# A change to a kernel

A Trainium2 kernel in raw Bass. Each change is traced through the code before it is run; then its result is given, and at the end why.

## The inputs

From the reference program:

~~~python
kernel_name = 'mk_decoder_preln_d2_seqx_r4_9524b0'
~~~

The reference program's inputs, by name, type and shape:

~~~text
x: float32 [2, 1024, 256]
ctx_1024: float32 [2, 64, 256]
mask_1x1xSxS2_bk0: bool [1, 1, 1024, 64]
mask_Bx1x1xS2_bf1: bool [2, 1, 1, 64]
L0_attn_Wq: float32 [256, 256]
L0_attn_Wk: float32 [256, 256]
L0_attn_Wv: float32 [256, 256]
L0_attn_Wo: float32 [256, 256]
L0_attn_quadrant_weights: float32 [4]
L0_xattn_Wq: float32 [256, 256]
L0_xattn_bq: float32 [256]
L0_xattn_Wk: float32 [256, 256]
L0_xattn_bk: float32 [256]
L0_xattn_Wv: float32 [256, 256]
L0_xattn_bv: float32 [256]
L0_xattn_Wo: float32 [256, 256]
L0_xattn_bo: float32 [256]
L0_ffn_router_weight: float32 [8, 256]
L0_ffn_ff_pre_act_weight: float32 [8, 1024, 256]
L0_ffn_gate_weight: float32 [8, 1024, 256]
L0_ffn_ff_post_act_weight: float32 [8, 256, 1024]
L1_attn_WQ: float32 [16, 16, 256]
L1_attn_WK: float32 [16, 16, 256]
L1_attn_WV: float32 [16, 16, 256]
L1_attn_WO: float32 [256, 256]
L1_attn_gamma: float32 [256]
L1_attn_beta: float32 [256]
L1_xattn_Wq: float32 [256, 256]
L1_xattn_bq: float32 [256]
L1_xattn_Wk: float32 [256, 256]
L1_xattn_bk: float32 [256]
L1_xattn_Wv: float32 [256, 256]
L1_xattn_bv: float32 [256]
L1_xattn_Wo: float32 [256, 256]
L1_xattn_bo: float32 [256]
L1_ffn_gate_w: float32 [256, 8]
L1_ffn_gate_b: float32 [8]
L1_ffn_w1: float32 [8, 256, 1024]
L1_ffn_b1: float32 [8, 1024]
L1_ffn_w2: float32 [8, 1024, 256]
L1_ffn_b2: float32 [8, 256]
~~~

## The kernel

This version passes the check below. Parts that the changes do not touch are left out, as marked.

~~~python
from contextlib import ExitStack, contextmanager
import numpy as np
import concourse.bass as bass
from concourse import mybir
F32 = mybir.dt.float32
BF16 = mybir.dt.bfloat16
I32 = mybir.dt.int32
U32 = mybir.dt.uint32
U8 = mybir.dt.uint8
ALU = mybir.AluOpType
ACT = mybir.ActivationFunctionType
AX = mybir.AxisListType
P = 128
B, S, D, H, DH = 2, 1024, 256, 16, 16
# ... lines 15 to 19 left out
TB = S // P
# ... lines 21 to 28 left out
    def __init__(self, sem, per=1):
        self.sem, self.per, self.base = sem, per, LAG * per
    def upto(self, step, n=None):
        return self.base + self.per * step + (self.per if n is None else n)
class Chain:
    def __init__(self, eng, sem):
        self.eng, self.sem, self.n, self.loop = eng, sem, 0, None
# ... lines 36 to 41 left out
    def fori(self, count, k):
        with self.eng.Fori(0, count) as i:
            self.loop, self.k, before = i, k, self.n
            yield i
            assert self.n - before == k, f"{self.n - before} links in the body, not {k}"
        self.loop, self.n = None, before + count * k
def decoder(nc, x_in, ctxT, mask0, mask1, w, out):
    ctx = ExitStack()
    with ctx:
# ... lines 51 to 61 left out
        ps = ctx.enter_context(nc.psum_tensor("ps", [P, 8, 512], F32))
# ... lines 63 to 96 left out
        nochoice = float(1 << 20)
        desc = sb("desc", [P, E])
        first = sb("first", [P, E])
# ... lines 100 to 111 left out
        keys = Ct[:].rearrange("p t e -> p (t e)").rearrange("p (e t) -> p e t", t=NT)
        Kp = sb("Kp", [P, NT, E])
        tk = sb("tk", [P, 8, NT])
        top = [sb(f"top{k}", [P, NT]) for k in range(2)]
        gw_all = sb("gw", [P, 2, NT])
        gw = [gw_all[:, k, :] for k in range(2)]
        cand = sb("cand", [P, 3, E], I32)
        c24 = sb("c24", [P, 2, 4, E])
        c24b = sb("c24b", [P, 3, E], BF16)
        c8 = sb("c8", [P, E])
        c8b = sb("c8b", [P, E], BF16)
        slot = sb("slot", [P, 2, NT])
        slot_i = sb("slot_i", [P, 3, 2, NT], I32)
        lo_b = sb("lo_b", [P, 2, NT], BF16)
        hi_b = sb("hi_b", [P, 2, NT], BF16)
        gate3 = sb("gate3", [P, 3, 2, NT], BF16)
        gate_r = sb("gate_r", [P, 2, NT])
        iota_b = sb("iota_b", [P, P], BF16)
        tiles_b = sb("tiles_b", [P, NY], BF16)
        tile_of = sb("tile_of", [P, NT, NY], BF16)
        row_no = sb("row_no", [P, 1])
        spare = sb("spare", [P, NY])
        row1 = sb("row1", [P, NY])
        take = sb("take", [P, NY], U32)
        put = sb("put", [P, NY], U32)
        gates = sb("gates", [P, NY])
        before_e = sb("before_e", [P, E, E])
        tile_no = sb("tile_no", [P, NX])
        m3 = sb("m3", [P, E, E])
        n8 = sb("n8", [P, E])
        n8i = sb("n8i", [P, E], I32)
        base8 = sb("base8", [P, E])
        ex = sb("ex", [P, NX, E])
        exf = sb("exf", [P, NX])
        exi = sb("exi", [P, NX], I32)
        chain_dve = sem("chain_dve")
        chain_act = sem("chain_act")
        chain_pool = sem("chain_pool")
        barrier = sem("barrier")
        loaded = sem("loaded")
        x_part = [sem(f"x_part{q}") for q in range(4)]
        w_part = sem("w_part")
        stored = sem("stored")
        P_all = wide[:, 0:12288].bitcast(BF16).rearrange("p (b a m s) -> p b a m s", b=B, a=3, m=4)
        sa = ExitStack()
        ctx.enter_context(sa)
        def sbA(name, shape, dt=F32):
            return sa.enter_context(nc.sbuf_tensor(name, shape, dt))
        V_all = sbA("V_all", [P, B, H, TB, 32])
        QS = sbA("QS", [P, 4, S], BF16)
        turns_of_use = sbA("turns_of_use", [P, 4096])
        wqA, wkA, wkE, wvA = (turns_of_use[:, i * KC * D:(i + 1) * KC * D].rearrange("p (k d) -> p k d", k=KC)
                              for i in range(4))
        rest = turns_of_use[:, 2048:4096].rearrange("p (s m q) -> p s m q", s=2, m=4)
        PT = [m.rearrange("p (q s) -> p q s", q=8) for m in (turns_of_use[:], wide[:, 12288:16384])]
        qwB = sbA("qwB", [P, 4])
        qsm = sbA("qsm", [P, 4, 4])
        KS = sbA("KS", [P, 4, S], BF16)
        VS = sbA("VS", [P, 4, TB, 32])
        Osb = sbA("Osb", [P, 256])
        mx = sbA("mx", [P, 2, TB])
        mleft = sbA("mleft", [P, 2, TB])
        mpart = sbA("mpart", [P, 2, 3, TB], BF16)
        mrow = sbA("mrow", [24, 2, P], BF16)
        rec = sbA("rec", [P, 2, 4])
        EB = [(4, 5, 7)[i % 3] for i in range(63)] + [5]
        back_to = lambda i: next(d for d in range(1, 64) if EB[(i - d) % 64] == EB[i])
        TWO_ONES = float(np.array(0x3F803F80, np.uint32).view(np.float32))
        a_xn = sig("a_xn")
        a_tr = sig("a_tr")
        a_xt = sig("a_xt")
        a_qk = sig("a_qk")
        a_v = sig("a_v")
        a_p1 = sig("a_p1")
        a_r = sig("a_r")
        a_p2 = sig("a_p2")
        a_p3 = sig("a_p3")
        a_vs = sig("a_vs")
        a_fi = sig("a_fi")
        a_fa = sig("a_fa")
        h_ld = [sig(f"h_ld{s}", 13 * 16) for s in range(4)]
        h_mr = [sig(f"h_mr{s}", 16) for s in range(4)]
        h_s = sig("h_s", 8)
        h_rm = sig("h_rm", 8)
        h_mp = sig("h_mp")
        h_mt = sig("h_mt")
        h_mc = sig("h_mc")
        h_st = sig("h_st", 16)
        h_e = sig("h_e", 16)
        h_pv = sig("h_pv", 8)
        h_ev = sig("h_ev")
        h_fin = sig("h_fin")
        h_no = sig("h_no")
        sa.close()
        sx = ExitStack()
        ctx.enter_context(sx)
        def sbX(name, shape, dt=F32):
            return sx.enter_context(nc.sbuf_tensor(name, shape, dt))
        bq4 = sbX("bq4", [P, KC])
        kc = sbX("kc", [P, KC, B * SC])
        vd = sbX("vd", [P, B, D])
        hmask4 = sbX("hmask4", [P, 4])
        Kbd = sbX("Kbd", [P, B, KC, 4, SC])
        Vbd = sbX("Vbd", [P, B, D])
        ones_bd = sbX("ones_bd", [P, KC, 8, KC, 2])
        mask_no = sbX("mask_no", [P, TB, SC], U8)
        fill0 = sbX("fill0", [P, 1])
        mask1_u8 = sbX("mask1_u8", [P, B, SC], U8)
        mask1_f = sbX("mask1_f", [P, B, SC])
        oT1 = sbX("oT1", [P, KC, 2 * P])
        oT = sbX("oT", [P, KC, 2 * P])
        qT = sbX("qT", [P, KC, 2 * P])
        zt = sbX("zt", [P, 2 * P])
        rt = sbX("rt", [P, 8, 4])
        rz = sbX("rz", [P, 512])
        pr = sbX("pr", [P, 2, H, SC])
        mxx = sbX("mxx", [P, 2, H])
        prT = sbX("prT", [P, HG, 2 * P])
        x_ld = sem("x_ld")
        x_m1 = sem("x_m1")
        x_ctx = sig("x_ctx", 2)
        x_cr = sig("x_cr")
        x_ta, x_oa, x_wa, x_ra = sig("x_ta"), sig("x_oa"), sig("x_wa"), sig("x_ra")
        x_fia, x_fa, x_fid, x_fd, x_bo = sig("x_fia"), sig("x_fa"), sig("x_fid"), sig("x_fd"), sig("x_bo")
        x_xn, x_tb, x_xt, x_q, x_qe = sig("x_xn"), sig("x_tb"), sig("x_xt"), sig("x_q"), sig("x_qe")
        x_s, x_sm, x_e = sig("x_s", 2), sig("x_sm", 2), sig("x_e", 2)
        x_pt, x_pe = sig("x_pt", 4), sig("x_pe", 4)
        x_av, x_no, x_wo, x_rb = sig("x_av"), sig("x_no"), sig("x_wo"), sig("x_rb")
        x_xn2, x_td, x_xt2, x_lg, x_lo = sig("x_xn2"), sig("x_td"), sig("x_xt2"), sig("x_lg"), sig("x_lo")
        sg_ = ExitStack()
        ctx.enter_context(sg_)
        def sbG(name, shape, dt=F32):
            return sg_.enter_context(nc.sbuf_tensor(name, shape, dt))
        rows_of = [dram(f"rows_of{n}", [B * S, D]) for n in range(2)]
        sums_of = [dram(f"sums_of{n}", [B * S + NY * P, D]) for n in range(2)]
# ... lines 247 to 268 left out
        def behind(*shape):
            n = int(np.prod(shape))
# ... lines 271 to 365 left out
        q_sub, q_exp, v_set, ones_set, a_w = (sem(n) for n in ("q_sub", "q_exp", "v_set", "ones_set", "a_w"))
# ... lines 367 to 403 left out
        def norm_rows(v, out_, t):
            return v.tensor_scalar(out_, xr[:, bass.ds(t, 1), :].rearrange("p a d -> p (a d)"),
                                   mv[:, bass.ds(t, 1), 0:1].rearrange("p a b -> p (a b)"),
                                   nv[:, 0, bass.ds(t, 1)], ALU.subtract, ALU.mult)
# ... lines 408 to 412 left out
        def rsqrt(v, c, n4, var, eps):
            y, a, e, g = (n4[:, i] for i in range(4))
            c(v.tensor_scalar(e, var, float(eps), None, ALU.add))
            c(v.tensor_scalar(a.bitcast(I32), e.bitcast(I32), 1, None, ALU.logical_shift_right))
            c(v.tensor_scalar(y.bitcast(I32), a.bitcast(I32), -1.0, float(0x5F3759DF), ALU.mult, ALU.add))
# ... lines 418 to 476 left out
        def act_cross(act, c, layer):
# ... lines 478 to 492 left out
            def queries(U):
                act.wait_ge(x_q.sem, x_q.upto(U))
                act.wait_ge(x_s.sem, x_s.upto(U - 1))
                for m in range(KC):
                    ins = act.activation(qT[:, m, :], ps[:, TURN, m * 256:m * 256 + 256], ACT.Identity,
                                         bias=bq4[:, m:m + 1], scale=float(DH) ** -0.5)
# ... lines 499 to 537 left out
        def dve_set_up(v, c, layer):
            v.wait_ge(x_ld, X_LOADS[layer])
            c(v.tensor_scalar(bq4[:], bq[:], float(DH) ** -0.5, None, ALU.mult))
# ... lines 541 to 573 left out
        def dve_cross(v, c, layer, scale_last=None, add_last=None, last_head=None):
            S2 = ps[:, 0:2, :].rearrange("p r (h k) -> p (r h) k", k=SC)
            def softmax(u, U, j, between=None):
# ... lines 577 to 587 left out
                v.tensor_tensor(pr[:, j, :, :], S2, mxx[:, j, :].unsqueeze(2).to_broadcast([P, H, SC]),
                                ALU.subtract).then_inc(x_sm.sem, 1)
# ... lines 590 to 643 left out
        def finish_factors(pool, c, t0, t1, done):
# ... lines 645 to 648 left out
            pool.tensor_tensor(nmr[:, cols], zeros[:, 0:1].to_broadcast([P, n]), nv[:, 3, cols], ALU.subtract)\
# ... lines 650 to 670 left out
        def pe_turn(pe, rows, done, bank=TURN):
# ... lines 672 to 715 left out
        def dve_first_rows(v, c):
            for sl in range(4):
                v.wait_ge(h_ld[sl].sem, h_ld[sl].upto(B * H // 4 - 1))
# ... lines 719 to 727 left out
        def dve_first_queries(v):
# ... lines 729 to 735 left out
            for m in range(KC):
                ins = v.tensor_scalar(qT[:, m, :], ps[:, FORE, m * 256:m * 256 + 256], float(DH) ** -0.5,
# ... lines 738 to 765 left out
        def pe_cross(pe, layer, left=None):
# ... lines 767 to 796 left out
            def weigh(u, U):
                pe.wait_ge(x_pe.sem, x_pe.upto(U))
                pe.wait_ge(x_no.sem, x_no.upto(U - 1))
                pe.wait_ge(x_rb.sem, x_rb.upto(U - 1))
                for m in range(KC):
                    for g in range(4):
                        blk = 4 * (g // 2) + 2 * m + g % 2
                        pe.matmul(ps[32 * g:32 * g + 32, SUM, 0:2 * P],
                                  ones_bd[:, m, :, :, :].rearrange("p r n e -> p (r n e)"), prT[:, blk, :],
                                  start=(m == 0), stop=(m == KC - 1))
                for m in range(KC):
                    for g in range(4):
                        blk = 4 * (g // 2) + 2 * m + g % 2
                        f = m * P + 32 * g
                        ins = pe.matmul(ps[32 * g:32 * g + 32, OUT, m * 256:m * 256 + 256], Vbd[:, u // 4, f:f + 32],
                                        prT[:, blk, :], start=True, stop=True)
                ins.then_inc(x_av.sem, 1)
            for i in range(-2, NP + 3):
# ... lines 815 to 830 left out
                if here(i - 1):
                    weigh(i - 1, U - 1)
# ... lines 833 to 864 left out
        def dve_top2(v, c, layer):
# ... lines 866 to 868 left out
            v.tensor_tensor(pe_[:], lg[:], bc(t2(0)), ALU.subtract).then_inc(r_sub, 1)
# ... lines 870 to 902 left out
        def dve_route0(v, c):
# ... lines 904 to 932 left out
            c(v.tensor_scalar(c8[:], ps[:, 1, 0:E], -1.0, float(CAP), ALU.mult, ALU.add))
# ... lines 934 to 940 left out
            c(v.tensor_tensor(Ct[:], y, be(first[:]), ALU.add))
# ... lines 942 to 970 left out
        def dve_ids(v, c, layer, meanwhile):
# ... lines 972 to 986 left out
            v.tensor_scalar(row1[:], parts[1], float(P), None, ALU.mult)
# ... lines 988 to 993 left out
        def split_gates(v, c):
            c(v.tensor_copy(gate3[:, 0, :, :], gw_all[:]))
            c(v.tensor_tensor(gate_r[:], gw_all[:], gate3[:, 0, :, :], ALU.subtract))
            c(v.tensor_copy(gate3[:, 1, :, :], gate_r[:]))
            c(v.tensor_tensor(gate_r[:], gate_r[:], gate3[:, 1, :, :], ALU.subtract))
# ... lines 999 to 1132 left out
        def pe_experts0(pe):
# ... lines 1134 to 1144 left out
            def hidden(e, s, first=False):
                pe.wait_ge(f_w[s].sem, f_w[s].upto(e // 2))
                pe.wait_ge(f_te.sem, f_te.upto(e, 2) if first else f_te.upto(e))
                for q in range(16):
                    if first and q == 1:
                        pe_gates(pe, STEPS + 5)
                        turn(e, s, FIRST, 5)
                    if first and q == 8:
# ... lines 1153 to 1169 left out
            def expert(e, s, last=False, first=False):
                hidden(e, s, first)
# ... lines 1172 to 1178 left out
            expert(0, 0, first=True)
# ... lines 1180 to 1214 left out
        def dve_experts0(v, c):
            with c.fori(E // 2, 0) as i:
# ... lines 1217 to 1229 left out
        def dve_route1(v, c):
# ... lines 1231 to 1238 left out
            c(v.tensor_scalar(n8[:], ps[:, 1, 0:E], float(P - 1), None, ALU.add))
# ... lines 1240 to 1245 left out
            c(v.tensor_scalar(base8[:], base8[:], float(P), None, ALU.mult))
# ... lines 1247 to 1250 left out
            def tile_experts():
# ... lines 1252 to 1254 left out
                c(v.tensor_scalar(exf[:], exf[:], float(E - 1), None, ALU.min))
# ... lines 1256 to 1333 left out
        def dve_experts1(v, c):
# ... lines 1335 to 1353 left out
            with c.fori(NX // 2 - 1, 6) as i:
# ... lines 1355 to 1372 left out
        def pe_retention(pe):
# ... lines 1374 to 1396 left out
            def scores(t):
                for m in range(KC):
                    made = (e_x0, e_x1)[m]
                    pe.wait_ge(made.sem, made.upto(t))
                    pe.wait_ge(e_m.sem, e_m.upto(t - 1))
                    if m == 0:
                        pe.wait_ge(e_st.sem, e_st.upto(t - 1))
                        pe.wait_ge(e_gv.sem, e_gv.upto(t - 1, 1))
                    for r in range(4):
                        rows = slice(32 * r, 32 * r + 32)
                        ins = pe.matmul(ps[:, 4 + r, m * 256:m * 256 + 256], qkT[rows, KC + m, :],
                                        qbd[rows, m, :, :].rearrange("p h q -> p (h q)"), start=True, stop=True)
                ins.then_inc(e_s.sem, 1)
            def weigh(t):
                alone = t % TB == 0
                pe.wait_ge(e_rs.sem, e_rs.upto(t - 2))
                pe.wait_ge(e_sq.sem, e_sq.upto(t - 1))
                pe.wait_ge(e_vc.sem, e_vc.upto(t))
                if not alone:
                    pe.wait_ge(e_st.sem, e_st.upto(t - 1))
                    for m in range(KC):
                        pe.matmul(ps[:, 3, m * P:m * P + P], State[:, m, :], qkT[:, m, :], start=(m == 0), stop=False)
                for m in range(KC):
                    pe.wait_ge(e_m.sem, e_m.upto(t, m + 1))
                    for e in range(2):
                        for g in range(4):
                            ins = pe.matmul(ps[32 * g:32 * g + 32, 3, m * P:m * P + P],
                                            spaced[:, t % 2, 4 * m + g, 2 * e:2 * e + 2, :].rearrange("p a d -> p (a d)"),
                                            wS[:, m, 2 * g + e, :], start=alone and m == e == 0,
                                            stop=(m == KC - 1 and e == 1))
                ins.then_inc(e_av.sem, 1)
# ... lines 1428 to 1448 left out
            for i in range(-2, NT):
                if i == 0:
                    keep_going(pe, 6, TURN)
                if on(i):
                    scores(i)
                if on(i + 1):
                    project(i + 1)
                if on(i):
                    weigh(i)
# ... lines 1458 to 1513 left out
        def dve_retention(v, c):
# ... lines 1515 to 1525 left out
            def rotated(t):
# ... lines 1527 to 1536 left out
                v.tensor_tensor(rot[:, :, :, 0], rot[:, :, :, 0], hf[:, :, :, 0], ALU.subtract).then_inc(e_ro.sem, 1)
# ... lines 1538 to 1557 left out
            def variances(t):
# ... lines 1559 to 1561 left out
                v.tensor_scalar(gnv[:, 1, :].rearrange("p (c n) -> p c n", n=4),
                                gsum[:].rearrange("p (c r) -> p c r", r=32)[:, :, 0:4], float(DH * LN_EPS),
# ... lines 1564 to 1674 left out
        def _(sp):
# ... lines 1676 to 1680 left out
                sp.dma_start(dst, src).then_inc(w_part, 16)
            for q in range(1, 4):
                sp.dma_start(xr[:, 4 * q:4 * q + 4, :], xv[:, 4 * q:4 * q + 4, :]).then_inc(x_part[q], 16)
            load(sp, desc[:], w["c_desc"])
            load(sp, first[:], w["c_first"])
            load(sp, bits[:], w["c_bits"])
            load(sp, lowf[:], w["c_lower"])
            load(sp, before_e[:], w["c_before"])
            load(sp, tile_no[:], w["c_tiles"])
            def fetch(n, sl, parts=(0, 1, 2)):
                b, m, r = n // H, (n % H) // HG, (n % HG) * DH
                if n % H == 0 and 0 in parts:
                    for done in (a_p1, a_p2, a_p3, a_vs):
                        sp.wait_ge(done.sem, done.upto(4 * b + 3))
                for part in parts:
                    count, row = ((3, 0), (2, 48), (1, 80))[part]
                    for k in range(count):
                        to = slice(row + k * DH, row + k * DH + DH)
                        sp.dma_start(QS[to, sl, :], P_all[r:r + DH, b, part, m, :]).then_inc(h_ld[sl].sem, 16)
                        sp.dma_start(KS[to, sl, :], P_all[r:r + DH, b, k, 2 + m, :]).then_inc(h_ld[sl].sem, 16)
                if 2 in parts:
                    sp.dma_start(VS[:, sl, :, :], V_all[:, b, n % H, :, :]).then_inc(h_ld[sl].sem, 16)
            def rows(n, sl):
                sp.wait_ge(h_mc.sem, h_mc.upto(n))
                sp.dma_start(QS[96:99, sl, :], mrow[:, sl % 2, :]).then_inc(h_mr[sl].sem, 16)
            sp.wait_ge(v_set, 1)
            for n in range(3):
                fetch(n, n)
            sp.wait_ge(ones_set, 1)
            rows(0, 0)
            def head(n, hh, last=False):
                if not last or hh < 1:
                    sp.wait_ge(h_pv.sem, h_pv.upto(n - 1))
                    fetch(n + 3, (hh + 3) % 4, (0, 2))
                if not last or hh < 3:
                    rows(n + 1, (hh + 1) % 4)
                if not last or hh < 1:
                    fetch(n + 3, (hh + 3) % 4, (1,))
            for n in range(B * H - 4):
                head(n, n % 4)
                if 4 <= n < 12:
                    sp_cross_weights(sp, 0, n - 4, 8)
            for hh in range(4):
                head(B * H - 4 + hh, hh, True)
                if hh == 2:
                    for sl in range(4):
                        sp.wait_ge(h_ld[sl].sem, h_ld[sl].upto(B * H // 4 - 1))
                sp_weights0(sp, hh // 2, hh // 2, (range(0, 2), range(2, 3))[hh % 2])
            sp.wait_ge(h_no.sem, h_no.upto(B * H - 1))
            sp_retention(sp)
            sp_rows(sp, 0)
            meet(sp, 2)
            sp_cross_weights(sp, 1)
            sp_experts0(sp)
            sp.wait_ge(e_rs.sem, e_rs.upto(NT - 1))
            sp_output_weights(sp)
            sp_rows(sp, 1)
            meet(sp, 4)
            sp_experts1(sp)
            finish(sp)
        @block.gpsimd
        def _(pool):
            c = Chain(pool, chain_pool)
            c(pool.memset(zeros[:], 0.0))
            c(pool.memset(onesb[:], 1.0))
            c(pool.memset(root[:], -0.5))
            c(pool.memset(eps[:], LN_EPS))
            pool.memset(KS[96:99, :, :].rearrange("p n s -> p (n s)").bitcast(F32), TWO_ONES).then_inc(ones_set, 1)
            pool.wait_ge(ones_set, 1)
            pool.iota(iota_b[:], pattern=[[1, P]], base=0, channel_multiplier=0, allow_small_or_imprecise_dtypes=True)
            pool.iota(tiles_b[:], pattern=[[1, NY]], base=0, channel_multiplier=0, allow_small_or_imprecise_dtypes=True)
            pool.iota(tile_of[:], pattern=[[1, NT], [0, NY]], base=0, channel_multiplier=0,
                      allow_small_or_imprecise_dtypes=True)
            pool.iota(row_no[:], pattern=[[0, 1]], base=1, channel_multiplier=1, allow_small_or_imprecise_dtypes=True)
            pool.iota(spare[:], pattern=[[P, NY]], base=B * S + 1, channel_multiplier=1,
                      allow_small_or_imprecise_dtypes=True).then_inc(r_iota, 1)
            for s in sigs[0:OWN_SIGS]:
                pool.sem_inc(s.sem, LAG * s.per)
            for n in range(2):
                pool.wait_ge(a_fi.sem, a_fi.upto(n))
                finish_factors(pool, c, 2 * n, 2 * n + 2, a_fa)
            pool.wait_ge(a_w, 1)
            beside = V_all[:].rearrange("p b h t c -> p (b h t) c")
            pool.memset(beside[:, :, DH:DH + 1], 1.0)
            for q in range(16):
                ins = pool.memset(beside[:, 16 * q:16 * q + 16, DH + 1:32], 0.0)
            ins.then_inc(v_set, 1)
            pool.wait_ge(v_set, 1)
            def split_max(n, s):
                pool.wait_ge(h_rm.sem, h_rm.upto(n))
                pool.wait_ge(h_mt.sem, h_mt.upto(n - 2))
                none = zeros[:, 0:1].to_broadcast([P, TB])
                c(pool.tensor_tensor(mpart[:, s, 0, :], none, mx[:, s, :], ALU.subtract))
                c(pool.tensor_tensor(mleft[:, 0, :], mx[:, s, :], mpart[:, s, 0, :], ALU.add))
                c(pool.tensor_tensor(mpart[:, s, 1, :], none, mleft[:, 0, :], ALU.subtract))
                c(pool.tensor_tensor(mleft[:, 1, :], mleft[:, 0, :], mpart[:, s, 1, :], ALU.add))
                pool.tensor_tensor(mpart[:, s, 2, :], none, mleft[:, 1, :], ALU.subtract).then_inc(h_mp.sem, 1)
            with c.fori(B * H // 2, 2 * 4) as i:
                for s in range(2):
                    split_max(2 * i + s, s)
            pool_first_rows(pool, c)
            pool_cross(pool, c, 0)
            meet(pool, 2)
            pool_experts0(pool)
            follow(pool, 3)
            pool_retention(pool, c)
            pool_cross(pool, c, 1)
            meet(pool, 4)
            pool_experts1(pool)
        @block.scalar
        def _(act):
            c = Chain(act, chain_act)
            for s in sigs[OWN_SIGS:]:
                act.sem_inc(s.sem, LAG * s.per)
            act.wait_ge(q_sub, 1)
            act.activation(qsm[:, 2, :], qsm[:, 1, :], ACT.Exp).then_inc(q_exp, 1)
            act.wait_ge(a_fa.sem, a_fa.upto(1))
            act.wait_ge(a_xn.sem, a_xn.upto(0))
            act_rows(act, 1, xn[:, 1, :, :], a_xn)
            def turned(u):
                act.wait_ge(a_tr.sem, a_tr.upto(u))
                act.wait_ge(a_v.sem, a_v.upto(u - 2))
                act.copy(xT[:, u % 2, :, :], ps[:, u % 2, :].rearrange("p (k q) -> p k q", k=KC))\
                   .then_inc(a_xt.sem, 1)
            def qk_of(u, part):
                return P_all[:, u // 4, part, :, (u % 4) * 256:(u % 4) * 256 + 256]
            turned(0)
            for u in range(NP):
                s = u % 2
                if u + 1 < NP:
                    turned(u + 1)
                act.wait_ge(a_qk.sem, a_qk.upto(u))
                act.copy(qk_of(u, 0), ps[:, 2 + 2 * s:4 + 2 * s, :].rearrange("p m (n q) -> p (m n) q", n=2))\
                   .then_inc(a_p1.sem, 1)
                act.wait_ge(a_v.sem, a_v.upto(u))
                t0 = (u % 4) * 2
                act.copy(V_all[:, u // 4, :, t0:t0 + 2, 0:DH].rearrange("p h j d -> p j h d"),
                         ps[:, 6 + s, :].rearrange("p (j h d) -> p j h d", j=2, h=H))\
                   .then_inc(a_vs.sem, 1)
                act.wait_ge(a_r.sem, a_r.upto(u))
                act.copy(qk_of(u, 1), rest[:, s, :, :]).then_inc(a_p2.sem, 1)
            def exps(n, hh, q0, q1):
                for q in range(q0, q1):
                    act.wait_ge(h_st.sem, h_st.upto(n, q + 1))
                    act.wait_ge(h_pv.sem, h_pv.upto(n - 1, q // 2 + 1))
                    act.activation(PT[q // 8][:, q % 8, :], ps[:, EB[16 * hh + q], :], ACT.Exp).then_inc(h_e.sem, 1)
            def evac(n):
                act.wait_ge(h_pv.sem, h_pv.upto(n))
                act.wait_ge(h_fin.sem, h_fin.upto(n - 1))
                act.copy(Osb[:], ps[:, 6, 0:256]).then_inc(h_ev.sem, 1)
            def head(n, hh, first=False):
                exps(n, hh, 0, 3)
                if not first:
                    evac(n - 1)
                exps(n, hh, 3, 16)
            act.wait_ge(a_p3.sem, a_p3.upto(NP - 1))
            for n in range(4):
                head(n, n, n == 0)
            with act.Fori(1, B * H // 4) as i:
                for hh in range(4):
                    head(4 * i + hh, hh)
            evac(B * H - 1)
            act_cross(act, c, 0)
            meet(act, 2)
# ... lines 1845 to 1858 left out
        def _(v):
# ... lines 1860 to 1869 left out
                c(row_stats(v, t, 2))
                begin_factors(v, t, t + 2, a_fi)
            v.wait_ge(a_fa.sem, a_fa.upto(0))
            ln_rows(v, 0, 0, a_xn, a_tr)
            v.wait_ge(w_part, W_LOADS)
            c(v.tensor_reduce(qsm[:, 0, 0:1], qwB[:], AX.X, ALU.max))
            v.tensor_scalar(qsm[:, 1, :], qwB[:], qsm[:, 0, 0:1], None, ALU.subtract).then_inc(q_sub, 1)
            v.wait_ge(q_exp, 1)
            c(v.tensor_reduce(qsm[:, 0, 0:1], qsm[:, 2, :], AX.X, ALU.add))
            c(v.reciprocal(qsm[:, 0, 1:2], qsm[:, 0, 0:1]))
            c(v.tensor_scalar(qsm[:, 3, :], qsm[:, 2, :], qsm[:, 0, 1:2], float((DH // 2) ** -0.5),
                              ALU.mult, ALU.mult))
            half = lambda m, e: m.rearrange("p k (h e d) -> p (k h) e d", h=H, e=2)[:, :, e, :]
            for e in range(2):
                c(v.tensor_scalar(half(wkE, e), half(wkA, 0), qsm[:, 3, 2 * e:2 * e + 1], None, ALU.mult))
                ins = v.scalar_tensor_tensor(out=half(wkE, e), in0=half(wkA, 1),
                                             scalar=qsm[:, 3, 2 * e + 1:2 * e + 2], in1=half(wkE, e),
                                             op0=ALU.mult, op1=ALU.add)
            ins.then_inc(a_w, 1)
            def qk_of(u, part):
                return P_all[:, u // 4, part, :, (u % 4) * 256:(u % 4) * 256 + 256]
            def qk_rest(u, s):
                v.wait_ge(a_p1.sem, a_p1.upto(u))
                v.wait_ge(a_p3.sem, a_p3.upto(u - 2))
                v.tensor_tensor(rest[:, s, :, :],
                                ps[:, 2 + 2 * s:4 + 2 * s, :].rearrange("p m (n q) -> p (m n) q", n=2),
                                qk_of(u, 0), ALU.subtract).then_inc(a_r.sem, 1)
            def qk_last(u, s):
                v.wait_ge(a_p2.sem, a_p2.upto(u))
                v.tensor_tensor(qk_of(u, 2), rest[:, s, :, :], qk_of(u, 1), ALU.subtract).then_inc(a_p3.sem, 1)
            c(v.tensor_copy(identb[:], ident[:]))
            factors_of(1, 2)
            v.wait_ge(a_xn.sem, a_xn.upto(1))
            for u in range(2, NP):
                if u == 4:
                    factors_of(2, 4)
                ln_rows(v, u, u % 2, a_xn, a_tr)
                if u > 2:
                    qk_last(u - 3, (u - 3) % 2)
                qk_rest(u - 2, u % 2)
            qk_last(NP - 3, 1)
            qk_rest(NP - 2, 0)
            qk_last(NP - 2, 0)
            qk_rest(NP - 1, 1)
            qk_last(NP - 1, 1)
            v.wait_ge(loaded, A_LOADS)
            c(v.tensor_copy(lower[:], lowf[:]))
            def maxima(n, s, t0, t1):
                for t in range(t0, t1):
                    v.wait_ge(h_s.sem, h_s.upto(n, t + 1))
                    v.tensor_reduce(mx[:, s, t:t + 1], ps[:, 2 * (t % 2):2 * (t % 2) + 2, :], AX.XY,
                                    ALU.max).then_inc(h_rm.sem, 1)
            def copy_max(n, s, sl, step):
                v.wait_ge(h_mt.sem, h_mt.upto(n))
                v.wait_ge(h_mr[sl].sem, h_mr[sl].upto(step - 1) if sl >= 2 else h_mr[sl].upto(step - 1))
                v.tensor_copy(mrow[:, s, :], ps[0:24, 6, 0:P // 2].bitcast(BF16)).then_inc(h_mc.sem, 1)
            def normalise(n):
                v.wait_ge(h_fin.sem, h_fin.upto(n))
                y = ps[:, 6, 256:512].rearrange("p (j c d) -> p j c d", j=2, c=4)
                c(v.reciprocal(rec[:].unsqueeze(3), y[:, :, :, DH:DH + 1]))
                o = O_all[:, bass.ds((n // H) * TB, TB), bass.ds((n % H) * DH, DH)]\
                    .rearrange("p (c j) d -> p j c d", c=4)
                v.tensor_tensor(o, y[:, :, :, 0:DH], rec[:].unsqueeze(3).to_broadcast([P, 2, 4, DH]),
                                ALU.mult).then_inc(h_no.sem, 1)
# ... lines 1934 to 1946 stand in the diff
                    dve_first_queries(v)
            maxima(0, 0, 0, 8)
            maxima(1, 1, 0, 6)
            copy_max(0, 0, 0, 0)
            maxima(1, 1, 6, 8)
            for n in range(4):
                head(n, n, 0, n == 0)
            with c.fori(B * H // 4 - 2, 4) as i:
                for hh in range(4):
                    head(4 * i + 4 + hh, hh, i + 1)
            for hh in range(4):
                head(B * H - 4 + hh, hh, B * H // 4 - 1, False, True)
            dve_cross(v, c, 0, last_head=lambda: normalise(B * H - 1))
            meet(v, 2)
            dve_route0(v, c)
            dve_experts0(v, c)
            meet(v, 3)
            scale_last, add_last = dve_retention(v, c)
            dve_cross(v, c, 1, scale_last, add_last)
            leave(v)
            dve_route1(v, c)
            dve_experts1(v, c)
        @block.tensor
        def _(pe):
            def project(u, s):
                pe.wait_ge(a_xt.sem, a_xt.upto(u))
                pe.wait_ge(a_r.sem, a_r.upto(u - 2))
                for m in range(4):
                    wm = (wqA, wkE)[m // 2]
                    for k in range(KC):
                        ins = pe.matmul(ps[:, 2 + 2 * s + m // 2, (m % 2) * 256:(m % 2) * 256 + 256],
                                        wm[:, k, (m % 2) * P:(m % 2) * P + P], xT[:, s, k, :],
                                        start=(k == 0), stop=(k == KC - 1))
                ins.then_inc(a_qk.sem, 1)
                pe.wait_ge(a_vs.sem, a_vs.upto(u - 2))
                for j in range(2):
                    for k in range(KC):
                        ins = pe.matmul(ps[:, 6 + s, j * 256:j * 256 + 256], xT[:, s, k, j * P:j * P + P],
                                        wvA[:, k, :], start=(k == 0), stop=(k == KC - 1))
                ins.then_inc(a_v.sem, 1)
            pe.wait_ge(w_part, W_LOADS)
            transpose_rows(pe, 0, 0, 0, a_xn, a_xt, a_tr)
            pe.wait_ge(a_w, 1)
            with pe.Fori(0, NP // 2 - 1) as i:
                for s in range(2):
                    transpose_rows(pe, 2 * i + s + 1, 1 - s, 1 - s, a_xn, a_xt, a_tr)
                    project(2 * i + s, s)
            transpose_rows(pe, NP - 1, 1, 1, a_xn, a_xt, a_tr)
            project(NP - 2, 0)
            project(NP - 1, 1)
            for s_ in (a_xt, a_r, a_vs):
                pe.wait_ge(s_.sem, s_.upto(NP - 1))
            keep_going(pe, 12, 4)
            def scores(n, sl, t):
                pe.wait_ge(h_rm.sem, h_rm.upto(n, t - 1))
                for q in range(2):
                    ins = pe.matmul(ps[:, 2 * (t % 2) + q, :], QS[0:96, sl, t * P:t * P + P],
                                    KS[0:96, sl, q * 512:q * 512 + 512], start=True, stop=True)
                ins.then_inc(h_s.sem, 1)
            def scores_t(n, sl, q0, q1):
                for q in range(q0, q1):
                    step = 16 * sl + q
                    pe.wait_ge(h_e.sem, h_e.upto(n, q + 1 - back_to(step)))
                    pe.matmul(ps[:, EB[step], :], KS[0:99, sl, q // 2 * P:q // 2 * P + P],
                              QS[0:99, sl, q % 2 * 512:q % 2 * 512 + 512], start=True, stop=True)\
                      .then_inc(h_st.sem, 1)
            def weigh(n, sl, t0, t1):
                pe.wait_ge(h_e.sem, h_e.upto(n, 2 * t1))
                for t in range(t0, t1):
                    for g in range(4):
                        q = 2 * t + g // 2
                        ins = pe.matmul(ps[32 * g:32 * g + 32, 6, 0:256], VS[:, sl, t, :],
                                        PT[q // 8][:, q % 8, (g % 2) * 256:(g % 2) * 256 + 256],
                                        start=(t == 0), stop=(t == TB - 1))
                    ins.then_inc(h_pv.sem, 1)
            def turn_sums(n):
                pe.wait_ge(h_ev.sem, h_ev.upto(n))
                pe.wait_ge(h_no.sem, h_no.upto(n - 1))
                for j in range(2):
                    ins = pe.transpose(ps[:, 6, 256 + j * P:256 + j * P + P], Osb[:, j * P:j * P + P], ident[:])
                ins.then_inc(h_fin.sem, 1)
            def turn_max(n, s):
                pe.wait_ge(h_mp.sem, h_mp.upto(n))
                pe.wait_ge(h_mc.sem, h_mc.upto(n - 1))
                pe.wait_ge(h_ev.sem, h_ev.upto(n - 2))
                pe.wait_ge(h_no.sem, h_no.upto(n - 3))
                pe.transpose(ps[0:24, 6, 0:P // 2].bitcast(BF16),
                             mpart[:, s, :, :].rearrange("p a t -> p (a t)"), identb[:])\
                  .then_inc(h_mt.sem, 1)
            def head(n, hh, i, first=False, last=False):
                sl, s2 = hh, (hh + 2) % 4
                ahead = not (last and hh >= 2)
# ... lines 2039 to 2046 stand in the diff
                        pe_context(pe, 0)
                    elif (hh, t) == (2, 4):
                        pe_first_projection(pe)
                    elif (hh, t) == (3, 2):
                        pe_first_turn(pe)
                    elif (hh, t) == (3, 4):
                        pe_queries(pe, 0, FORE)
# ... lines 2054 to 2082 stand in the diff
                for t in range(TB):
                    scores(n, n, t)
                    keep_going(pe, 2, 4)
                    if n == 1 and t == 4:
                        turn_max(0, 0)
            keep_going(pe, 6, 4)
            for n in range(4):
                head(n, n, 0, n == 0)
            with pe.Fori(1, B * H // 4 - 1) as i:
                for hh in range(4):
# ... lines 2093 to 2099 stand in the diff
            pe_route0(pe)
            pe_experts0(pe)
            meet(pe, 3)
            pe.wait_ge(x_ld, X_LOADS[1])
            pe_context(pe, 1)
            pe_cross(pe, 1, pe_retention(pe))
            leave(pe)
            keep_going(pe, 20, 4)
            pe_count(pe, STEPS + 6)
            pe_before(pe, STEPS + 7)
            keep_going(pe, 12, 4)
            pe_ids(pe, STEPS + 8, 1)
            keep_going(pe, 18, 4)
            pe_experts1(pe)
_NAMES = ["x", "ctx_1024", "mask_1x1xSxS2_bk0", "mask_Bx1x1xS2_bf1"]
def kernel(**inputs):
    import concourse.bacc as _bacc
    from concourse.bass_utils import run_bass_kernel_spmd as _run
    nc = _bacc.Bacc("TRN2", target_bir_lowering=False, num_devices=1)
    arrays, aps = {}, {}
    def give(name, a):
        a = np.ascontiguousarray(a)
        arrays["in_" + name] = a
        aps[name] = nc.dram_tensor("in_" + name, a.shape, mybir.dt.from_np(a.dtype), kind="ExternalInput").ap()
    give("c_ident", np.eye(P, dtype=np.float32))
    rows = np.arange(P)
    give("c_sel", (rows[:, None] % 64 == np.arange(64)[None, :]).astype(np.float32))
    give("c_desc", np.tile(E - np.arange(E, dtype=np.float32), (P, 1)))
    give("c_first", np.tile(CAP * np.arange(E, dtype=np.float32), (P, 1)))
    give("c_before", np.tile(np.tri(E, E, -1, dtype=np.float32)[None], (P, 1, 1)))
    give("c_tiles", np.tile(np.arange(NX, dtype=np.float32), (P, 1)))
    give("c_bits", np.tile((1 << np.arange(29, -1, -1))[None, :, None], (P, 1, E)).astype(np.int32))
    give("c_lower", (rows[:, None] < rows[None, :]).astype(np.float32))
    give("c_hmask", (rows[:, None] // DH == np.arange(HG)[None, :]).astype(np.float32))
    give("c_halves", (rows[:, None] // SC == np.arange(2)[None, :]).astype(np.float32))
    g = 1.0 - 2.0 ** (-5.0 - np.arange(H))
    spot = np.arange(P)[:, None] + 1
    give("c_decay", np.stack([g ** spot, g ** -spot], 1).astype(np.float32))
    gd = (g ** P).reshape(KC, HG).repeat(DH, 1)
    give("c_gP", gd.T.astype(np.float32))
    give("c_bdg", ((rows[:, None, None] // DH == rows[None, None, :] // DH) * gd.T[:, :, None]).astype(np.float32))
    give("c_causal", (rows[:, None] <= rows[None, :]).astype(np.float32))
    give("c_keep", np.tile((np.arange(NT) % TB != TB - 1).astype(np.float32), (P, 1)))
    rate = (10.0 ** (-4.0 * np.arange(0, DH, 2, dtype=np.float32) / DH)).astype(np.float32)
    turn = (np.arange(S, dtype=np.float32)[:, None] * rate[None, :]).astype(np.float64)
    give("c_turns", np.stack([np.cos(turn), np.sin(turn)]).reshape(2, TB, P, DH // 2)
         .transpose(2, 0, 1, 3).astype(np.float32))
    for name, a in inputs.items():
        a = np.asarray(a)
        if name == "ctx_1024":
            a = a.reshape(B * SC, D).T
        elif name.startswith("L0_xattn_W"):
            a = a.T
        elif name in ("L1_attn_WQ", "L1_attn_WK", "L1_attn_WV"):
            a = a.reshape(D, D).T
        elif name in ("L0_ffn_ff_pre_act_weight", "L0_ffn_gate_weight", "L0_ffn_ff_post_act_weight"):
            a = a.transpose(0, 2, 1)
        elif name in ("L1_attn_gamma", "L1_attn_beta", "L0_xattn_bq", "L0_xattn_bk", "L1_xattn_bq", "L1_xattn_bk"):
            a = a.reshape(KC, P).T
        elif name == "L1_ffn_b1":
            a = a.reshape(E, F // P, P).transpose(2, 0, 1)
        elif name == "L0_ffn_router_weight":
            a = a.T
        give(name, a)
# ... lines 2164 to 2167 left out
~~~

## The check

Each version is built for the chip and then run in the instruction-level simulator with its race detector on. The run must end, and the outputs must be finite and agree with the reference within bounds. A version can fail by a data race, a semaphore race, a deadlock, NaN or inf, wrong values, a read of memory that it has not written, or a refusal by the build. The simulator fills memory that was never written with NaN and refuses most reads of bytes that still belong to an earlier tile.

## Change 1, to the kernel above

~~~diff
--- before.py
+++ after.py
@@ -1934,13 +1934,13 @@
             def head(n, hh, i, first=False, last=False):
                 ahead = not (last and hh >= 2)
                 if ahead:
-                    maxima(n + 2, hh % 2, 0, 2)
+                    maxima(n + 2, hh % 2, 0, 3)
                 if not first:
                     normalise(n - 1)
                 if not (last and hh == 3):
                     copy_max(n + 1, (hh + 1) % 2, (hh + 1) % 4, i + (hh + 1) // 4)
                 if ahead:
-                    maxima(n + 2, hh % 2, 2, 8)
+                    maxima(n + 2, hh % 2, 3, 8)
                 if last and hh == 2:
                     dve_first_rows(v, c)
                 if last and hh == 3:
@@ -2039,8 +2039,7 @@
                 pe.wait_ge(h_mr[sl].sem, h_mr[sl].upto(i))
                 def ahead_scores(t):
                     if ahead:
-                        for tt in (t, t + 1):
-                            scores(n + 2, s2, tt)
+                        scores(n + 2, s2, t)
                     elif (hh, t) == (2, 0):
                         pe_first_rows(pe)
                     elif (hh, t) == (2, 2):
@@ -2054,29 +2053,35 @@
                     elif (hh, t) == (3, 6):
                         pe_first_scores(pe)
                 scores_t(n, sl, 0, 3)
-                if not first:
-                    weigh(n - 1, (sl + 3) % 4, 6, 8)
-                scores_t(n, sl, 3, 4)
                 if ahead:
                     pe.wait_ge(h_ld[s2].sem, h_ld[s2].upto(i + (hh + 2) // 4))
                 ahead_scores(0)
-                scores_t(n, sl, 4, 6)
+                if not first:
+                    weigh(n - 1, (sl + 3) % 4, 4, 8)
+                scores_t(n, sl, 3, 4)
+                ahead_scores(1)
+                scores_t(n, sl, 4, 5)
+                if not first:
+                    turn_sums(n - 1)
+                scores_t(n, sl, 5, 6)
+                ahead_scores(2)
+                scores_t(n, sl, 6, 8)
+                ahead_scores(3)
+                scores_t(n, sl, 8, 9)
                 if not (last and hh == 3):
                     turn_max(n + 1, (hh + 1) % 2)
-                if not first:
-                    turn_sums(n - 1)
-                scores_t(n, sl, 6, 8)
-                ahead_scores(2)
-                scores_t(n, sl, 8, 11)
+                scores_t(n, sl, 9, 10)
+                ahead_scores(4)
+                scores_t(n, sl, 10, 12)
                 pe.wait_ge(h_no.sem, h_no.upto(n - 1))
                 pe.wait_ge(h_mc.sem, h_mc.upto(n if last and hh == 3 else n + 1))
-                weigh(n, sl, 0, 3)
-                scores_t(n, sl, 11, 12)
-                ahead_scores(4)
-                scores_t(n, sl, 12, 15)
-                weigh(n, sl, 3, 6)
+                weigh(n, sl, 0, 4)
+                scores_t(n, sl, 12, 13)
+                ahead_scores(5)
+                scores_t(n, sl, 13, 15)
+                ahead_scores(6)
                 scores_t(n, sl, 15, 16)
-                ahead_scores(6)
+                ahead_scores(7)
             pe.wait_ge(ones_set, 1)
             for n in range(2):
                 pe.wait_ge(h_ld[n].sem, h_ld[n].upto(0))
@@ -2093,7 +2098,7 @@
                     head(4 * i + hh, hh, i)
             for hh in range(4):
                 head(B * H - 4 + hh, hh, B * H // 4 - 1, False, True)
-            weigh(B * H - 1, 3, 6, 8)
+            weigh(B * H - 1, 3, 4, 8)
             turn_sums(B * H - 1)
             pe_cross(pe, 0)
             meet(pe, 2)
~~~

### Trace

1. The diff, hunk by hunk.
 - DVE `head`: `maxima(n + 2, …)` is split at tile 3 instead of 2, around `normalise(n - 1)` and `copy_max(n + 1, …)`. Banks 0-3 and 6; `h_s`, `h_rm`.
 - PE `ahead_scores(t)`: issues one score tile instead of two; the last-heads branches keep their even `t` keys.
 - PE `head`: the `h_ld[s2]` wait and `ahead_scores(0)` move before the weighing of n-1. `weigh` splits 4+4 instead of 3+3+2. `turn_sums(n - 1)` now precedes `turn_max(n + 1, …)`. Ahead tiles 0-7 are interleaved singly.
 - Tail: `weigh(B * H - 1, 3, 4, 8)`.

2. Are all tiles still covered once? `scores_t` runs 0-3, 3-4, 4-5, 5-6, 6-8, 8-9, 9-10, 10-12, 12-13, 13-15, 15-16: sixteen. Ahead tiles 0 to 7: eight. `weigh(n)` does 0-4 in its own head and 4-8 in the next, eight `h_pv` increments; the tail finishes head 31. The even keys (2,0), (2,2), (2,4), (3,2), (3,4), (3,6) all still occur. Counts close.

3. Can the score tiles and maxima lock? `scores(n+2, t)` waits for `h_rm.upto(n+2, t - 1)`, which means the maxima of tiles 0 to t-2. Tiles 3 and 4 need maxima up to 1 and 2, both before `normalise` on DVE. Maximum 2 needs score tile 2, issued before `turn_max`. `normalise(n-1)` needs `turn_sums(n-1)`, issued after `scores_t` 4 with no need of maximum 2. `copy_max(n+1)` needs `turn_max(n+1)`, issued before ahead tile 4. Tile 5 needs maximum 3, behind `copy_max`; the PE has issued everything that requires. No cycle in a middle head such as n=8, nor at n=0, where the n-1 work is skipped.

4. Does ACT get its inputs? `exps(n, 0..3)` waits for `h_pv.upto(n-1, 1)` or 2; the previous head's `weigh(n-1, 0, 4)` gives 4. Then `evac(n-1)` needs all eight, which follow from `weigh(n-1,4,8)` after `h_e.upto(n-1,16)`. Exponentials 8 to 15 of n-1 need at most `h_pv(n-2)` = 8, given at the start of head n-1. `weigh(n,0,4)` needs eight exponentials, and `scores_t` has issued 0-11. `scores_t` 11 waits for about nine exponentials, all free of `weigh(n)`. This closes, including the sl=0 wrap, where the bank distances are 4, 2, 4.

5. Does the earlier `h_ld[s2]` wait lock? Head n+2 is fetched by SP in its head n-1, after `h_pv(n-2)` and, for part 1, after `h_mc(n)`. The PE has already passed `h_mr[sl]` for row n, which follows `h_mc(n)`. Neither depends on `weigh(n-1,4,8)`. The slot reused by fetch n+3 is still protected by the full `h_pv(n-1)`. Closed.

6. Does an accumulation group in bank 6 get broken? Between `weigh(n,0,4)` and `weigh(n,4,8)` of the next head, the PE issues `scores_t` into banks 4, 5, 7 and scores into 0-3. `turn_sums` and `turn_max` both lie outside that interval. The group's `start` bits stay intact in the ordinary heads. For head 30, `pe_first_rows` now stands inside the interval; its lines are left out, so its bank is not judged.

7. The last two heads. `pe_context(pe, 0)` now stands before `turn_max(31)`, earlier it stood after. Whether it waits on work behind `copy_max(31)` is in left-out lines. `pe_first_projection` and `pe_queries` come after every PE step that DVE needs to reach `dve_first_rows` and `dve_first_queries`. Nothing printed fails.

8. What does the swap of `turn_sums` and `turn_max` do in bank 6? `turn_sums(n-1)` increments `h_fin`. DVE's `normalise(n-1)` waits for it and reads `ps[:, 6, 256:512]` on all partitions, twice: `reciprocal`, then `tensor_tensor`. `turn_max(n+1)` writes `ps[0:24, 6, 0:P // 2]`: bank 6, quadrant 0. The columns differ, but the Trainium skill's PSUM page says a TensorE write and a VectorE read in one bank × quadrant collide even at disjoint columns.

9. Which wait orders them? Take n=8. `turn_max(9)` waits for `h_mp(9)`, `h_mc(8)`, `h_ev(7)` and `h_no.upto(6)`. The read in question is `normalise(7)`, which increments `h_no` for step 7. `h_mp(9)` depends on `h_rm(9)`, complete in DVE head 7, before `normalise(7)`. `h_ev(7)` comes from ACT, before `turn_sums(7)`. `h_mc(8)` was also in DVE head 7. None covers it.

10. Do the PE steps in between carry the order? After `turn_sums(7)` come `scores_t` 5, ahead 2, `scores_t` 6-7, ahead 3, `scores_t` 8. `scores_t` waits on `h_e` only. Ahead 3 waits for maximum 1 of head 10, and DVE issues maxima 0-2 before `normalise(7)`. `pe.wait_ge(h_no.sem, h_no.upto(n - 1))` stands later, after `scores_t` 12's predecessors and before `weigh(n,0,4)`. So no path leads from the read to the write.

11. Did the former order close this? Formerly `turn_max(9)` came before `turn_sums(7)`. `normalise(7)` could only start after `h_fin(7)`, hence after the PE's in-order `turn_max(9)`, and the earlier read `normalise(6)` was covered by `h_no.upto(6)`. The reversed order removes that. It recurs in every head with n at least 1 that has a `turn_max`. Timing may keep them apart: ACT paces `scores_t` 6-8, but maximum 2 also delays `normalise`.

12. Other bank-6 pairs: `weigh(n,0,4)` still follows `h_no(n-1)` and `h_mc(n+1)`, and `turn_sums(n-1)` follows the previous head's `h_mc(n)` wait and `h_ev(n-1)`. These close.

13. Weighing: semaphore counts and progress hold. The fault expected first is the unordered pair of `turn_max(n+1)` writing and `normalise(n-1)` reading bank 6 in quadrant 0, first possible in head 1. The forecast is a PSUM bank conflict reported as a data race; the doubt is whether disjoint columns and timing let it escape.

Verdict before the run: it fails with a data race (chance of passing: 30 in 100).

### Result

The version failed with a data race.

~~~text
PsumBankConflict: PSUM bank conflict (core 0): PE WRITE(ps) and the earlier DVE READ(ps) both use PSUM bank 6, partitions 0-31, and nothing orders them: the earlier instruction is DVE instruction #127 and engine PE is only synchronized with DVE instructions through #125.
Prior Instruction I-4482 : DVE Reciprocal wait:S[h_fin]>=5 out=[dt.float32@rec_set:[[8, 128], [1, 8]]] in=[dt.float32@ps_set+3344:[[4096, 128], [32, 8]]]  update:S[chain_dve]++1
Current Instruction I-7506 :  PE Matmult wait:S[h_no]>=4 out=[dt.bfloat16@ps_set+6144:[[8192, 24], [1, 128]]] in=[dt.bfloat16@identb_set:[[128, 128], [1, 128]], dt.bfloat16@mpart_set:[[48, 128], [1, 24]]] start_tensor_calc=True stop_tensor_calc=True is_transpose=True tile_size=(128, 32) tile_position=(0, 0)  update:S[h_mt]++1
~~~

## Trying a fix

Steps 8 to 11 found it: DVE #127, `reciprocal` in `normalise(n - 1)`, races `turn_max(n + 1)`; PE knows DVE through #125. The `turn_max` wait `S[h_no]>=4` is one step short of counting the `normalise` behind `S[h_fin]>=5`. With the new order, `turn_max(n)` must await `h_no` of step n-2.

~~~diff
--- before.py
+++ after.py
@@ -2030,5 +2030,5 @@
                 pe.wait_ge(h_mc.sem, h_mc.upto(n - 1))
                 pe.wait_ge(h_ev.sem, h_ev.upto(n - 2))
-                pe.wait_ge(h_no.sem, h_no.upto(n - 3))
+                pe.wait_ge(h_no.sem, h_no.upto(n - 2))
                 pe.transpose(ps[0:24, 6, 0:P // 2].bitcast(BF16),
                              mpart[:, s, :, :].rearrange("p a t -> p (a t)"), identb[:])\
~~~

`h_no` rises on the second DVE read, so both bank-6 reads precede the transpose. No lock follows: `normalise(n - 1)` needs maxima 0-2 and `turn_sums(n - 1)`, all supplied before `turn_max(n + 1)`. In head 0 the wait asks for step -1, within the initial count. The remaining risk is head 30: `pe_first_rows` now lies inside an open group and `pe_context` before `turn_max(31)`, both resting on left-out lines. Chance of passing: 68 in 100.

The patched version passed the check.

The run confirms that the missing order was the fault; the patched version was not run on a chip. The patch cures it, asking for exactly the `normalise` that was uncounted. It gives up any overlap of `turn_max(n + 1)` with `normalise(n - 1)`. By the printed code, issuing `turn_max` before `turn_sums` again would also mend it, though that was not run and takes back that swap of the change.

## Why change 1 failed

The rule that decides the case is that two engines on one bank × quadrant must be ordered; the Trainium skill's PSUM page measured it for disjoint columns too. Before the change, PE program order protected these lines: `h_fin` could rise only after `turn_max` had finished.

On a chip an actual overlap raises `PSUM_COLLISION` and can give the reader wrong data; whether the timing overlaps there is not run.

The trace in hindsight. The forecast of the failure was right. Steps 8 to 10 decided it and hold. Step 13's "first possible in head 1" cannot be checked against the message: its waits give the distance between the two indices, but the head number also needs `LAG`, whose line is left out. The result settles step 11's doubt whether timing might hide the pair: the checker objects to the missing order. Steps 6 and 7 left `pe_first_rows` and `pe_context` unjudged, since their lines are left out; the patched version keeps both where the change put them and passes, so neither fails this check there.

To carry over. When two PE instructions that write one PSUM bank are swapped, find which other engine's read the later one used to release, and check that the instruction now issued second is ordered after that read wherever the two share a quadrant of the bank, even where the columns are disjoint.
